# A change to a kernel

A Trainium2 kernel in Tile. Each change is traced through the code before it is run; then its result is given, and at the end why.

## The reference

~~~python
import numpy as np
import jax
import jax.numpy as jnp
def _softmax(x, axis=-1):
    return jax.nn.softmax(x, axis=axis)
def _gelu(x):
    return jax.nn.gelu(x, approximate=True)
def _silu(x):
    return jax.nn.silu(x)
def _sigmoid(x):
    return jax.nn.sigmoid(x)
def _layernorm(x, axis=-1, eps=1e-5):
    m = jnp.mean(x, axis=axis, keepdims=True)
    v = jnp.var(x, axis=axis, keepdims=True)
    return (x - m) / jnp.sqrt(v + eps)
def _scatter_add(tgt, idx, src, axis=0):
    return tgt.at[idx].add(src)
def _segment_sum(src, seg, n):
    return jax.ops.segment_sum(src, seg, n)
kernel_name = 'mk_conv_preact_d2_conv_nhwc512_b660c7'
def setup_inputs(seed: int = 0):
    np.random.seed(seed)
    _w = jnp.asarray
    def _rec_inputs():
        import jax
        import jax.numpy as jnp
        _gk = jax.random.key(seed)
        x = -0.0002928 + 1 * jax.random.normal(jax.random.fold_in(_gk, 1), (8, 32, 32, 512), jnp.float32)
        return x
    x = _rec_inputs()
    def _L0_conv_setup():
        import jax, jax.numpy as jnp
        import numpy as np
        DIM = 512
        HEAD_DIM = 32
        NUM_HEADS = DIM // HEAD_DIM
        SCALE = HEAD_DIM ** (-0.5)
        key = jax.random.key(seed)
        k1, k2, k3 = jax.random.split(key, 3)
        B, H, W, C = (8, 32, 32, DIM)
        x = jax.random.normal(k1, (B, H, W, C), dtype=jnp.float32)
        w_qkv = jax.random.normal(k2, (C, 3 * C), dtype=jnp.float32) * C ** (-0.5)
        w_proj = jax.random.normal(k3, (C, C), dtype=jnp.float32) * C ** (-0.5)
        b_proj = jnp.zeros((C,), dtype=jnp.float32)
        return {'x': x, 'w_qkv': w_qkv, 'w_proj': w_proj, 'b_proj': b_proj}
    _L0_conv_all = _L0_conv_setup()
    _L0_conv_in = {k: v for k, v in _L0_conv_all.items() if k in ('w_qkv', 'w_proj', 'b_proj', )}
    del _L0_conv_all
    def _L1_conv_setup():
        import jax, jax.numpy as jnp
        import numpy as np
        NUM_HEADS = 4
        KEY_DIM = 128
        def rel_to_abs(rel):
            B, heads, L, ww, dim = rel.shape
            flat = rel.reshape(B, heads, L, ww * (2 * ww - 1))[:, :, :, ww - 1:-1]
            return flat.reshape(B, heads, L, ww, 2 * (ww - 1))[..., :ww]
        def relative_logits(pos_q, pos_emb_w, pos_emb_h):
            q_w = jnp.transpose(pos_q, (0, 3, 1, 2, 4))
            rel_w = jnp.einsum('bhxyd,dr->bhxyr', q_w, pos_emb_w)
            rel_w = rel_to_abs(rel_w)
            q_h = jnp.transpose(pos_q, (0, 3, 2, 1, 4))
            rel_h = jnp.einsum('bhyxd,dr->bhyxr', q_h, pos_emb_h)
            rel_h = rel_to_abs(rel_h)
            rel_h = jnp.transpose(rel_h, (0, 1, 3, 2, 4))
            return rel_w[:, :, :, :, None, :] + rel_h[:, :, :, :, :, None]
        key = jax.random.key(seed)
        ks = jax.random.split(key, 7)
        B, H, W, C = (8, 32, 32, 512)
        emb = NUM_HEADS * KEY_DIM
        stddev = KEY_DIM ** (-0.5)
        return {'x': jax.random.normal(ks[0], (B, H, W, C), jnp.float32), 'Wq': jax.random.normal(ks[1], (C, emb), jnp.float32) * 0.02, 'Wk': jax.random.normal(ks[2], (C, emb), jnp.float32) * 0.02, 'Wv': jax.random.normal(ks[3], (C, emb), jnp.float32) * 0.02, 'Wo': jax.random.normal(ks[4], (emb, emb), jnp.float32) * 0.02, 'pos_emb_w': jax.random.normal(ks[5], (KEY_DIM, 2 * W - 1), jnp.float32) * stddev, 'pos_emb_h': jax.random.normal(ks[6], (KEY_DIM, 2 * H - 1), jnp.float32) * stddev}
    _L1_conv_all = _L1_conv_setup()
    _L1_conv_in = {k: v for k, v in _L1_conv_all.items() if k in ('Wq', 'Wk', 'Wv', 'Wo', 'pos_emb_w', 'pos_emb_h', )}
    del _L1_conv_all
    return {
        "x": x,
        "L0_conv_w_qkv": _L0_conv_in["w_qkv"],
        "L0_conv_w_proj": _L0_conv_in["w_proj"],
        "L0_conv_b_proj": _L0_conv_in["b_proj"],
        "L1_conv_Wq": _L1_conv_in["Wq"],
        "L1_conv_Wk": _L1_conv_in["Wk"],
        "L1_conv_Wv": _L1_conv_in["Wv"],
        "L1_conv_Wo": _L1_conv_in["Wo"],
        "L1_conv_pos_emb_w": _L1_conv_in["pos_emb_w"],
        "L1_conv_pos_emb_h": _L1_conv_in["pos_emb_h"],
    }
def reference(x, L0_conv_w_qkv, L0_conv_w_proj, L0_conv_b_proj, L1_conv_Wq, L1_conv_Wk, L1_conv_Wv, L1_conv_Wo, L1_conv_pos_emb_w, L1_conv_pos_emb_h):
    import jax
    import jax.numpy as jnp
    def _L0_conv_ref(x, w_qkv, w_proj, b_proj):
        import jax, jax.numpy as jnp
        import numpy as np
        DIM = 512
        HEAD_DIM = 32
        NUM_HEADS = DIM // HEAD_DIM
        SCALE = HEAD_DIM ** (-0.5)
        B, H, W, C = x.shape
        N = H * W
        xt = x.reshape(B, N, C)
        qkv = xt @ w_qkv
        qkv = qkv.reshape(B, N, 3, NUM_HEADS, HEAD_DIM)
        qkv = jnp.transpose(qkv, (2, 0, 3, 1, 4))
        q, k, v = (qkv[0], qkv[1], qkv[2])
        attn = jnp.einsum('bhid,bhjd->bhij', q * SCALE, k)
        attn = jax.nn.softmax(attn, axis=-1)
        out = jnp.einsum('bhij,bhjd->bhid', attn, v)
        out = jnp.transpose(out, (0, 2, 1, 3)).reshape(B, N, C)
        out = out @ w_proj + b_proj
        return out.reshape(B, H, W, C)
    def _L1_conv_ref(x, Wq, Wk, Wv, Wo, pos_emb_w, pos_emb_h):
        import jax, jax.numpy as jnp
        import numpy as np
        NUM_HEADS = 4
        KEY_DIM = 128
        def rel_to_abs(rel):
            B, heads, L, ww, dim = rel.shape
            flat = rel.reshape(B, heads, L, ww * (2 * ww - 1))[:, :, :, ww - 1:-1]
            return flat.reshape(B, heads, L, ww, 2 * (ww - 1))[..., :ww]
        def relative_logits(pos_q, pos_emb_w, pos_emb_h):
            q_w = jnp.transpose(pos_q, (0, 3, 1, 2, 4))
            rel_w = jnp.einsum('bhxyd,dr->bhxyr', q_w, pos_emb_w)
            rel_w = rel_to_abs(rel_w)
            q_h = jnp.transpose(pos_q, (0, 3, 2, 1, 4))
            rel_h = jnp.einsum('bhyxd,dr->bhyxr', q_h, pos_emb_h)
            rel_h = rel_to_abs(rel_h)
            rel_h = jnp.transpose(rel_h, (0, 1, 3, 2, 4))
            return rel_w[:, :, :, :, None, :] + rel_h[:, :, :, :, :, None]
        B, hh, ww, C = x.shape
        heads, kd = (NUM_HEADS, KEY_DIM)
        L = hh * ww
        scale = 1.0 / jnp.sqrt(jnp.asarray(kd, x.dtype))
        q = x @ Wq * scale
        attn_q = q.reshape(B, L, heads, kd).transpose(0, 2, 1, 3)
        pos_q = q.reshape(B, hh, ww, heads, kd)
        k = (x @ Wk).reshape(B, L, heads, kd).transpose(0, 2, 3, 1)
        v = (x @ Wv).reshape(B, L, heads, kd).transpose(0, 2, 1, 3)
        scores = attn_q @ k
        pos = relative_logits(pos_q, pos_emb_w, pos_emb_h)
        scores = scores + pos.reshape(B, heads, L, L)
        attn = jax.nn.softmax(scores, axis=-1)
        out = attn @ v
        out = out.transpose(0, 2, 1, 3).reshape(B, hh, ww, heads * kd)
        return out @ Wo
    def _gn(v, G=32, eps=1e-5):
        B_, H_, W_, C_ = v.shape
        g = v.reshape(B_, H_, W_, G, C_ // G)
        m = jnp.mean(g, axis=(1, 2, 4), keepdims=True)
        s = jnp.var(g, axis=(1, 2, 4), keepdims=True)
        return ((g - m) / jnp.sqrt(s + eps)).reshape(v.shape)
    def _ln_c(v, eps=1e-6):
        m = jnp.mean(v, axis=-1, keepdims=True)
        s = jnp.var(v, axis=-1, keepdims=True)
        return (v - m) / jnp.sqrt(s + eps)
    def _ln_t(v, eps=1e-5):
        m = jnp.mean(v, axis=-1, keepdims=True)
        s = jnp.var(v, axis=-1, keepdims=True)
        return (v - m) / jnp.sqrt(s + eps)
    def _to_tokens(v):
        B_, H_, W_, C_ = v.shape
        return v.reshape(B_, H_ * W_, C_)
    def _from_tokens(t, like):
        return t.reshape(like.shape)
    x = x + _L0_conv_ref(_gn(x), L0_conv_w_qkv, L0_conv_w_proj, L0_conv_b_proj)
    x = x + _L1_conv_ref(_gn(x), L1_conv_Wq, L1_conv_Wk, L1_conv_Wv, L1_conv_Wo, L1_conv_pos_emb_w, L1_conv_pos_emb_h)
    return x
~~~

## The kernel

This version passes the check below. Parts that the changes do not touch are left out, as marked.

~~~python
import math
from contextlib import ExitStack, nullcontext
import concourse.bass as bass
import concourse.tile as tile
from concourse import mybir
from concourse.masks import make_identity
from concourse._compat import with_exitstack
F32 = mybir.dt.float32
F32R = mybir.dt.float32r
I32 = mybir.dt.int32
AF = mybir.ActivationFunctionType
ALU = mybir.AluOpType
AX = mybir.AxisListType
PSUM = bass.MemoryType.PSUM
P = 128
GROUP_CHANNELS = 16
GN_EPS = 1e-5
SUM_BOUND = 1e20
BLOCKS = 8
# ... lines 20 to 35 left out
):
    nc = tc.nc
    B, IH, IW, C = x.shape
    N = IH * IW
    CC = C // P
    NT = N // P
    NB = 512
    NH = N // NB
    D0 = 32
    H1, D1 = 4, 128
    HB = P // D0
    xf = x.rearrange("b h w c -> b (h w) c")
    of = out.rearrange("b h w c -> b (h w) c")
    consts = ctx.enter_context(tc.tile_pool(name="consts", bufs=1))
    mem = ctx.enter_context(tc.tile_pool(name="mem", bufs=1))
    small = ctx.enter_context(tc.tile_pool(name="small", bufs=1))
    psum = ctx.enter_context(tc.tile_pool(name="psum", bufs=1, space=PSUM))
    dram = ctx.enter_context(
        tc.tile_pool(name="scratch", bufs=1, space=bass.MemoryType.DRAM)
    )
    def block(name, shape=None, dtype=F32):
        return mem.tile(shape or [P, CC, N], dtype, tag="block", name=name, bufs=BLOCKS)
    def chunks(block):
        return [block[:, i, :] for i in range(CC)]
    def bank(name, shape=None):
        return psum.tile(shape or [P, NB], F32, tag="bank", name=name, bufs=3)
    ident = consts.tile([P, P], F32, tag="ident", name="ident")
    make_identity(nc, ident)
    ones = consts.tile([P, P], F32, tag="ones", name="ones")
    nc.gpsimd.memset(ones, 1.0)
    bproj_sb = consts.tile([P, CC], F32, tag="bproj_sb", name="bproj_sb")
    with nc.allow_non_contiguous_dma(reason="512 values, once"):
        nc.gpsimd.dma_start(bproj_sb, b_proj.rearrange("(cc p) -> p cc", p=P))
    pw_sb = consts.tile([P, 2 * IW - 1], F32, tag="pw_sb", name="pw_sb")
# ... lines 70 to 76 stand in the diff
        for u in range(4):
            rows = slice(32 * u, 32 * u + 32)
            eye = ident[rows, rows]
            eye = eye.unsqueeze(2) if u % 2 else eye.unsqueeze(1)
            nc.vector.tensor_copy(sel[rows], eye.to_broadcast([32, IH, IW]))
    sel_flat = sel.rearrange("p x y -> p (x y)")
    n_checks = B * (CC + H1) * NH
    checks = consts.tile([P, n_checks], F32, tag="checks", name="checks")
    check_at = [0]
# ... lines 86 to 92 stand in the diff
            self.w = w.rearrange("(cc p) n -> p cc n", p=P)[:, :, col0 : col0 + NB]
        def fetch(self, queue):
            t = self.t = block(f"prep_{self.name}")
            whole = t[:, : CC // 2, :].rearrange("p a (b n) -> p (a b) n", n=NB)
            queue.dma_start(whole, self.w)
        def add_up(self, engine, store, keep=False):
            t = self.t
            whole = t[:, : CC // 2, :].rearrange("p a (b n) -> p (a b) n", n=NB)
            sums = t[:, CC // 2 :, :].rearrange("p a (b c n) -> p (a b) c n", c=HC, n=HN)
# ... lines 102 to 106 left out
            d = dram.tile([P, 4, HC, HN], F32, tag="sums", name=f"ws_{self.name}", bufs=8)
            store.dma_start(d, sums)
            self.t = d
            self.kept = (whole, sums) if keep else None
        def factor(self, i):
            return [
                lambda w, t: quarter(w, 11),
                lambda w, t: quarter(w, 21),
                lambda w, t: quarter(w, 22),
                lambda w, t: t[:, 3],
                lambda w, t: t[:, 0],
# ... lines 118 to 124 stand in the diff
            self.tiles = {}
            self.at = -1
            for i in ORDER:
                self.load(0, i)
        def load(self, n, i):
            if n >= len(self.plan):
                return
            m, rows, u = self.plan[n]
            if rows and u == 1:
                self.tiles[n, i] = self.tiles[n - 1, i]
                return
            got = []
            src = m.factor(i)
            if m.kept:
                got = [src[:, c, :] if rows else src[:, c, u * P : (u + 1) * P] for c in range(HC)]
                if i == ORDER[-1] and (u == 1 or rows):
                    m.kept = None
            elif rows:
                for c in range(HC):
                    t = mem.tile([P, HN], F32, tag="w", name=f"w_{m.name}_{n}_{i}_{c}", bufs=16)
                    nc.sync.dma_start(t, src[:, c, :])
                    got.append(t)
            else:
                t = mem.tile([P, HC, P], F32, tag="w", name=f"w_{m.name}_{n}_{i}", bufs=16)
                nc.sync.dma_start(t, src[:, :, u * P : (u + 1) * P])
                got = [t[:, c, :] for c in range(HC)]
            self.tiles[n, i] = got
        def unit(self, m, rows, u):
            self.at += 1
            assert self.plan[self.at] == (m, rows, u)
        def take(self, i):
            got = self.tiles.pop((self.at, i)) if self.plan[self.at][2] else self.tiles[self.at, i]
# ... lines 157 to 169 stand in the diff
            nc.sync.dma_start(xT[cc], kept[cc])
        return xT
    def by_blocks(dram_rows, at):
        return dram_rows.rearrange("(t j) c -> j t c", j=32)[:, :, at : at + 32]
    def load_blocks(b, cc, h):
        xs = mem.tile([P, NB // 32, 32], F32, tag="row", name=f"xs_{b}_{cc}_{h}", bufs=3)
        for a in range(P // 32):
            nc.sync.dma_start(
                xs[32 * a : 32 * a + 32],
                by_blocks(xf[b, h * NB : (h + 1) * NB, :], cc * P + 32 * a),
# ... lines 180 to 197 stand in the diff
                total, src.rearrange("p (g k) -> p g k", k=GROUP_CHANNELS), axis=AX.X, op=ALU.add
            )
            nc.vector.tensor_scalar(
                out.rearrange("p (g k) -> p g k", k=GROUP_CHANNELS),
                total.unsqueeze(2).to_broadcast([P, 2, GROUP_CHANNELS]),
                1.0 / GROUP_CHANNELS,
                None,
                op0=ALU.mult,
            )
        turned = small.tile([P, 32], F32, tag="turned", name=f"turned_{name}")
        with tc.issue_after(after().ins) if after is not None else nullcontext():
            nc.vector.transpose(turned, mv)
        avg = small.tile([P, 2, 32], F32, tag="avg", name=f"avg_{name}")
        averages(avg[:, 0, :], turned, 0)
        nc.vector.tensor_sub(turned, turned, avg[:, 0, :])
        nc.vector.tensor_mul(turned, turned, turned)
# ... lines 214 to 238 stand in the diff
        for g in range(P // 32):
            columns = slice(32 * g, 32 * g + 32)
            ins = nc.tensor.matmul(
# ... lines 242 to 245 left out
                stop=stop,
                skip_group_check=open_sum,
            )
# ... lines 249 to 268 stand in the diff
                for c in range(HC):
                    by_columns(out, w[c], f[:, c, :], start and c == 0, c == HC - 1, True)
            else:
                for t in range(2):
                    for c in range(HC):
                        by_columns(
                            out[:, t * HN : (t + 1) * HN],
                            f[:, c, (2 * u + t) * P : (2 * u + t + 1) * P],
                            w[c],
                            start and c == 0 and t == 0,
                            c == HC - 1,
                            True,
                        )
            stream.ahead(i)
        x = bank(f"x_{name}")
        product(x, 0, True)
# ... lines 285 to 290 stand in the diff
        nc.vector.tensor_add(a, y, p1)
        sink.early(p1, a)
        yield HC
        product(x, 1, False)
        sink.c11(x)
        yield HC
        product(y, 4, False)
        b = snapshot("es1", f"b_{name}")
# ... lines 299 to 317 stand in the diff
            self.dst, self.shape = dst, shape
        def early(self, p1, a):
# ... lines 320 to 322 left out
        def c11(self, x):
            nc.scalar.copy(self.dst[0][0], self.shape(x))
        def c12(self, y, p1):
            nc.vector.tensor_add(self.dst[1][0], self.shape(y), self.shape(p1))
        def c21(self, z, a):
            nc.vector.tensor_add(self.dst[0][1], self.shape(z), self.shape(a))
        def c22(self, b, p7):
            s = self.shape
            nc.gpsimd.tensor_tensor(self.dst[1][1], s(b), s(p7), op=ALU.add)
    class Onto:
        def __init__(self, dst, bias=None, then=lambda n, h: None):
            self.dst, self.bias, self.then = dst, bias, then
        def gather(self, n, h, t):
            part = self.dst[n][h]
            nc.gpsimd.tensor_tensor(part, part, t, op=ALU.add)
        def add(self, n, h, t):
            part = self.dst[n][h]
            if self.bias is None:
                nc.vector.tensor_add(part, t, part)
            else:
                nc.vector.scalar_tensor_tensor(
                    part, t, self.bias[n], part, op0=ALU.add, op1=ALU.add
                )
            self.then(n, h)
        def early(self, p1, a):
            self.gather(1, 0, p1)
            self.gather(0, 1, a)
        def middle(self, b):
            self.gather(1, 1, b)
        def c11(self, x):
            self.add(0, 0, x)
        def c12(self, y, p1):
            self.add(1, 0, y)
        def c21(self, z, a):
            self.add(0, 1, z)
        def c22(self, b, p7):
            self.add(1, 1, p7)
    def halves(x, u):
        return [[x[n * HC + u][:, h * NB : (h + 1) * NB] for h in range(NH)] for n in range(2)]
    def project_T(fs, m, y, name, units=(0, 1)):
# ... lines 363 to 369 stand in the diff
                for n in range(2)
            ]
            stream.unit(m, True, u)
            yield from seven(
                fs,
                u,
# ... lines 376 to 382 stand in the diff
        nc.scalar.copy(su, acc_sums)
        turned = mem.tile([P, NB], F32, tag="rec", name=f"tu_{name}", bufs=2)
        nc.vector.transpose(turned, su)
        few = turned.rearrange("p (t c) -> p t c", c=32)[:, :, 0]
        rec = mem.tile([P, NB // 32], F32, tag="few", name=f"rc_{name}", bufs=2)
        nc.vector.reciprocal(rec, few)
        at = check_at[0]
        check_at[0] += 1
        nc.vector.tensor_tensor_reduce(
# ... lines 392 to 394 left out
            op0=ALU.add,
# ... lines 396 to 405 left out
    def attention_0(q, k, v, b):
        steps = [(m, h, j) for m in (0, 2, 1, 3) for h in range(NH) for j in range(NT)]
        state = {}
        def front(m, h, j):
            name = f"0_{b}_{m}_{h}_{j}"
            ps = psum.tile([P, HB, NB], F32, tag="ps", name=f"ps_{name}", bufs=1)
            for i in range(2):
                some = slice(64 * i, 64 * i + 64)
                for r in range(HB):
                    rows = slice(r * D0, (r + 1) * D0)
                    nc.tensor.matmul(
                        ps[some, r, :],
                        k[m][rows, j * P + 64 * i : j * P + 64 * i + 64],
                        q[m][rows, h * NB : (h + 1) * NB],
# ... lines 420 to 422 left out
            e = mem.tile([P, HB, NB], F32, tag="e0", name=f"e_{name}", bufs=2)
            nc.scalar.activation(e, ps, AF.Exp, scale=D0 ** -0.5)
            return e
        def back(m, h, j, e):
# ... lines 427 to 431 left out
            for r in range(HB):
                c0 = (m * HB + r) * D0
                nc.tensor.matmul(
# ... lines 435 to 438 left out
                    stop=(j == NT - 1),
                )
            if j == 1:
                state["esum"] = mem.tile([P, HB, NB], F32, tag="es0", name=f"es_{name}", bufs=1)
# ... lines 443 to 447 left out
            nc.scalar.copy(q[m][:, h * NB : (h + 1) * NB], acc)
# ... lines 449 to 462 left out
        for at in steps:
            if "ended" in state:
                finish(*state.pop("ended"))
            e = front(*at)
            if pending is not None:
                back(*pending)
            pending = (*at, e)
            yield 2
        back(*pending)
        yield 1
        finish(*state.pop("ended"))
    def position_logits(q, posT, b):
        qv = q.rearrange("p h (x y) -> p h x y", y=IW)
        by_y = posT.rearrange("p h (x s r) -> p r s h x", r=2, s=IW // 2)
        by_x = posT.rearrange("p h (s r y) -> p r s h y", r=2, s=IH // 2)
        G = NB // (IW * H1)
        for t in range(IW // (2 * G)):
            pp = bank(f"pp_{b}_{t}", [P, G, H1, 32])
# ... lines 481 to 498 left out
            for r in range(2):
                for u, view in enumerate((by_y, by_x)):
                    view = view[:, r, t * G : (t + 1) * G]
                    rows = slice(64 * r + 32 * u, 64 * r + 32 * u + 32)
                    rests = slice(64 * (1 - r) + 32 * u, 64 * (1 - r) + 32 * u + 32)
                    nc.scalar.copy(view[rows], pp[rows])
                    parts.append((view[rests], pp[rows], view[rows].bitcast(F32)))
            yield -2
            for i, (rest, logits, greater) in enumerate(parts):
                nc.vector.tensor_sub(rest, logits, greater)
# ... lines 509 to 515 stand in the diff
            ps = bank(f"ps_{name}")
            keys = slice(j * P, (j + 1) * P)
            queries = slice(c * NB, (c + 1) * NB)
            nc.tensor.matmul(ps, k[h][:, keys], q[:, h, queries], start=True, stop=False)
            nc.tensor.matmul(ps, sel_flat[:, keys], posT[:, h, queries], start=False, stop=True)
            e = mem.tile([P, NB], F32, tag="e1", name=f"e_{name}", bufs=3)
            nc.scalar.activation(e, ps, AF.Exp, scale=1.0 / math.sqrt(D1))
            return e
        def back(h, c, j, e):
            name = f"1_{b}_{h}_{c}_{j}"
            if j == 0:
                state["acc"] = bank(f"acc_{name}")
                state["first"] = e
            acc = state["acc"]
            nc.tensor.matmul(
# ... lines 531 to 534 left out
                stop=(j == NT - 1),
            )
            if j == 1:
                state["esum"] = mem.tile([P, NB], F32, tag="es1", name=f"es_{name}", bufs=2)
# ... lines 539 to 541 left out
            if j < NT - 1:
                return
            nc.scalar.copy(q[:, h, c * NB : (c + 1) * NB], acc)
            state["ended"] = (h, c, state["esum"])
        def finish(h, c, esum):
            name = f"1_{b}_{h}_{c}"
            su = bank(f"sums_{name}")
# ... lines 549 to 551 left out
        for at in steps:
            e = front(*at)
            ended = state.pop("ended", None)
            if pending is not None:
                back(*pending)
            pending = (*at, e)
            if ended is not None:
                finish(*ended)
            yield 0
        back(*pending)
        yield 0
        finish(*state.pop("ended"))
    def load(b, st):
        x = xT = None
        parts = [(cc, h) for cc in range(CC) for h in range(NH)]
        ahead = [load_blocks(b, *parts[i]) for i in range(2)]
        for i, (cc, h) in enumerate(parts):
            xs = ahead.pop(0)
            if i + 2 < len(parts):
                ahead.append(load_blocks(b, *parts[i + 2]))
            if h == 0:
                yield 0
            if x is None:
                x = block(f"x0T_{b}")
                xT = chunks(x)
            nc.vector.transpose(xT[cc][:, h * NB : (h + 1) * NB], xs)
# ... lines 578 to 585 stand in the diff
        rows = block("x_rows", [P, NT, C])
        for t in range(NT):
            queue = nc.scalar if t % 2 else nc.sync
            queue.dma_start(rows[:, t, :], xf[0, t * P : (t + 1) * P, :])
        WV0.fetch(nc.sync)
        x = block("x0T_0")
        xT = chunks(x)
        for h in range(NH):
# ... lines 594 to 596 left out
            else:
                banks = [bank(f"turned_1_{cc}") for cc in range(CC - 1)]
                banks.append(psum.tile([P, NB], F32, tag="acc", name="turned_1", bufs=1))
            for t in range(NT // NH):
                for cc in range(CC):
                    nc.tensor.transpose(
                        banks[cc][:, t * P : (t + 1) * P],
                        rows[:, h * (NT // NH) + t, cc * P : (cc + 1) * P],
                        ident,
# ... lines 606 to 622 stand in the diff
        st["v"] = block("v0_0", [P, NT, C])
        yield from project_rows(fs, WV0, st["v"], "v0_0")
        st["q0"] = block("q0_0")
        st["q"] = chunks(st["q0"])
        st["k"] = chunks(block("k0_0"))
        yield from project_T(fs, WQ0, st["q"], "q0_0", (0,))
        yield from project_T(fs, WK0, st["k"], "k0_0", (0,))
    def rest_of_first(st):
# ... lines 631 to 637 stand in the diff
        yield from project_T(fs, WQ0, st["q"], f"q0_{b}")
        st["k"] = chunks(block(f"k0_{b}"))
# ... lines 640 to 661 stand in the diff
        yield from project_T(fs, WQ1, chunks(q), f"q1_{b}")
        posT = block(f"posT_{b}", dtype=F32R)
        k = chunks(block(f"k1_{b}"))
        v = block(f"v1_{b}", [P, NT, C])
        keys_and_values = chain(
# ... lines 667 to 682 stand in the diff
                ot = mem.tile([P, NB], F32, tag="row", name=f"ot_{b}_{m}_{h}", bufs=3)
                nc.vector.transpose(ot, xT[m][:, h * NB : (h + 1) * NB])
                ot = ot.rearrange("p (t i) -> p t i", i=32)
                for a in range(P // 32):
                    queue = nc.scalar if b == B - 1 and a % 2 else nc.sync
                    queue.dma_start(
                        by_blocks(of[b, h * NB : (h + 1) * NB, :], m * P + 32 * a),
                        ot[32 * a : 32 * a + 32],
# ... lines 691 to 697 stand in the diff
            if at >= start and (at - start) % gap in places:
                cost += next(side, 0)
            yield cost
        yield from side
    def run(part):
        for _ in part:
            pass
    def side_by_side(first, rest, total):
        steps = CC * NH * NT + 1
        done = 0
        at = 0
        for _ in first:
            at += 1
            while done * steps < total * at:
                cost = next(rest, None)
                if cost is None:
                    done = total * steps
                    break
                done += cost
        run(rest)
    def chain(*parts):
        for part in parts:
            yield from part
    def marked():
        in_place[0] = True
        return
        yield
    def later(part, *args):
        yield from part(*args)
    PRODUCT = 2 * len(ORDER) * HC
    SECOND = 3 * PRODUCT - 8
    ALONE = 4
# ... lines 730 to 732 left out
    def units(m, rows=False):
        return [(m, rows, u) for u in range(2)]
# ... lines 735 to 749 left out
    for m in (WQ0, WK0):
        m.fetch(nc.sync)
# ... lines 752 to 754 left out
    def other_sums():
        for m in (WP, WQ1, WK1, WV1, WO):
            m.fetch(nc.gpsimd)
            m.add_up(nc.gpsimd, nc.gpsimd)
            yield 0
    def at_once(do):
        do()
        return
        yield
    run(before_first(states[0]))
    for b in range(B + 1):
        rest, total = [], 0
        s = [None] * 2 + states + [None] * 2
# ... lines 768 to 797 stand in the diff
            side_by_side(attention_0(here["q"], here["k"], here["v"], b), chain(*rest), total)
        else:
            run(chain(*rest))
    run(after_1(B - 1, states[B - 1]))
    worst = small.tile([P, 1], F32, tag="worst", name="worst")
    nc.vector.tensor_reduce(worst, checks, axis=AX.X, op=ALU.max)
    bad = small.tile([P, 1], F32, tag="bad", name="bad")
    nc.vector.tensor_scalar(bad, worst, SUM_BOUND, None, op0=ALU.is_gt)
    pf = bank("pf", [P, 1])
    nc.tensor.matmul(pf, ones, bad, start=True, stop=True)
    nc.vector.tensor_copy(flag, pf)
def both_paths(tc: tile.TileContext, *args: bass.AP):
    with tc.tile_pool(name="verdict", bufs=1) as verdict:
# ... lines 811 to 830 left out
):
    nc = tc.nc
    B, IH, IW, C = x.shape
    N = IH * IW
    CC = C // P
    NT = N // P
    NB = 512
    NH = N // NB
    H0, D0 = 16, 32
    H1, D1 = 4, 128
    HB = P // D0
    xf = x.rearrange("b h w c -> b (h w) c")
    of = out.rearrange("b h w c -> b (h w) c")
    consts = ctx.enter_context(tc.tile_pool(name="g_consts", bufs=1))
    big = ctx.enter_context(tc.tile_pool(name="g_big", bufs=5))
    work = ctx.enter_context(tc.tile_pool(name="g_work", bufs=2))
    small = ctx.enter_context(tc.tile_pool(name="g_small", bufs=4))
# ... lines 848 to 850 left out
    def load_weight(w, name, chunks=1):
        t = consts.tile([P, CC, w.shape[1]], F32, tag=name, name=name)
# ... lines 853 to 885 left out
    neg_half = consts.tile([P, CC], F32, tag="neg_half", name="neg_half")
    nc.gpsimd.memset(neg_half, -0.5)
    sel = consts.tile([P, IH, IW], F32, tag="sel", name="sel")
    for q in range(4):
        rows = slice(32 * q, 32 * q + 32)
# ... lines 891 to 907 left out
        xT = big.tile([P, CC, N], F32, tag="big", name="g_xT")
# ... lines 909 to 924 left out
    def group_norm(xT, name):
        mv = small.tile([P, CC, 2], F32, tag="mv", name=f"mv_{name}")
        for cc in range(CC):
            st = small.tile([P, NH, 6], F32, tag="st", name=f"st_{name}_{cc}")
            for h in range(NH):
                nc.vector.bn_stats(st[:, h, :], xT[:, cc, h * NB : (h + 1) * NB])
            nc.vector.bn_aggr(mv[:, cc, :], st.rearrange("p h s -> p (h s)"))
        pm = ps_a.tile([P, CC], F32, tag="pa", name=f"pm_{name}")
        nc.tensor.matmul(pm, gavg, mv[:, :, 0], start=True, stop=True)
        mean = small.tile([P, CC], F32, tag="mean", name=f"mean_{name}")
        nc.vector.tensor_copy(mean, pm)
        off = small.tile([P, CC], F32, tag="off", name=f"off_{name}")
        nc.vector.tensor_sub(off, mv[:, :, 0], mean)
        nc.vector.tensor_mul(off, off, off)
        nc.vector.tensor_add(off, off, mv[:, :, 1])
        pv = ps_a.tile([P, CC], F32, tag="pa", name=f"pv_{name}")
        nc.tensor.matmul(pv, gavg, off, start=True, stop=True)
        var = small.tile([P, CC], F32, tag="var", name=f"var_{name}")
        nc.vector.tensor_scalar_add(var, pv, GN_EPS)
        rstd = small.tile([P, CC], F32, tag="rstd", name=f"rstd_{name}")
        nc.gpsimd.tensor_tensor(rstd, var, neg_half, op=ALU.pow)
        xn = big.tile([P, CC, N], F32, tag="big", name=f"xn_{name}")
        for cc in range(CC):
            nc.vector.tensor_scalar(
                xn[:, cc, :],
                xT[:, cc, :],
                mean[:, cc : cc + 1],
                rstd[:, cc : cc + 1],
                op0=ALU.subtract,
                op1=ALU.mult,
            )
        return xn
# ... lines 957 to 971 left out
    def project_rows(xn, w, col0, name):
        y = big.tile([P, NT, C], F32, tag="big", name=name)
        for t in range(NT):
            pa = ps_a.tile([P, C], F32, tag="pa", name=f"pa_{name}_{t}")
            for cc in range(CC):
                nc.tensor.matmul(
                    pa,
                    xn[:, cc, t * P : (t + 1) * P],
                    w[:, cc, col0 : col0 + C],
                    start=(cc == 0),
                    stop=(cc == CC - 1),
                )
            evacuate(y[:, t, :], pa)
        return y
# ... lines 986 to 989 left out
        nc.scalar.activation(e, ps, AF.Exp, bias=nmax, scale=1.0, accum_out=rsum)
# ... lines 991 to 998 left out
    def attention_0(qT, kT, v, b):
# ... lines 1000 to 1002 left out
        def front(m, it, p):
            name = f"0_g_{m}_{it}_{p}"
            if p == 0:
                state[m, it] = (
                    small.tile([P, HB], F32, tag="rsum", name=f"rs_{name}"),
# ... lines 1008 to 1025 left out
        def back(m, it, p, es):
# ... lines 1027 to 1056 left out
        for at in pairs:
# ... lines 1058 to 1063 left out
    def position_logits(qT, b):
        posT = work.tile([P, H1 // 2, N], F32, tag="posT", name=f"posT_g", bufs=1)
        qv = qT.rearrange("p (i e) (x y) -> p e i x y", e=2, y=IW)
        by_y = posT.rearrange("p i (x y) -> p y i x", y=IW)
        by_x = posT.rearrange("p i (x y) -> p x i y", y=IW)
        G = NB // (IW * H1 // 2)
        for t in range(IW // G):
            pp = ps_a.tile([P, G, H1 // 2, 32], F32, tag="pa", name=f"pp_g_{t}")
            for g in range(G):
                s = t * G + g
                for e in range(2):
                    nc.tensor.matmul(
                        pp[64 * e : 64 * e + 32, g],
                        pw_sb[:, IW - 1 - s : 2 * IW - 1 - s],
                        qv[:, e, :, :, s],
                        start=True,
                        stop=True,
                    )
                    nc.tensor.matmul(
                        pp[64 * e + 32 : 64 * e + 64, g],
                        ph_sb[:, IH - 1 - s : 2 * IH - 1 - s],
                        qv[:, e, :, s, :],
                        start=True,
                        stop=True,
                    )
            for q in range(4):
                rows = slice(32 * q, 32 * q + 32)
                view = by_x if q % 2 else by_y
                if t % 2:
                    nc.scalar.copy(view[rows, t * G : (t + 1) * G], pp[rows])
                else:
                    nc.vector.tensor_copy(view[rows, t * G : (t + 1) * G], pp[rows])
        return posT
    def attention_1(qT, kT, v, posT, b):
        aoT = big.tile([P, CC, N], F32, tag="big", name=f"ao1_g")
        QT = 2
        steps = [(h, it) for h in range(H1) for it in range(NT)]
        state = {}
        def front(h, it):
            name = f"1_g_{h}_{it}"
            if it % QT == 0:
                state[h, it // QT] = (
                    small.tile([P, QT], F32, tag="rsum", name=f"rs_{name}"),
# ... lines 1107 to 1110 left out
            rows = slice(64 * (h % 2), 64 * (h % 2) + 64)
# ... lines 1112 to 1121 left out
        def back(h, it, e):
# ... lines 1123 to 1146 left out
            q0 = (it - QT + 1) * P
# ... lines 1148 to 1150 left out
        for at in steps:
# ... lines 1152 to 1157 left out
    def one_batch(b):
        xT = load_transposed(b)
# ... lines 1160 to 1181 left out
        posT = position_logits(qT, b)
# ... lines 1183 to 1217 left out
def kernel(**inputs):
# ... lines 1219 to 1223 left out
    for name in _INS:
        a = np.ascontiguousarray(inputs[name])
        arrays[f"in_{name}"] = a
        args.append(
            nc.dram_tensor(f"in_{name}", a.shape, mybir.dt.from_np(a.dtype), kind="ExternalInput").ap()
        )
    args.append(nc.dram_tensor("out_0", arrays["in_x"].shape, F32, kind="ExternalOutput").ap())
# ... lines 1231 to 1234 left out
~~~

## The check

Each version is built for the chip and then run in the instruction-level simulator with its race detector on. The run must end, and the outputs must be finite and agree with the reference within bounds. A version can fail by a data race, a semaphore race, a deadlock, NaN or inf, wrong values, a read of memory that it has not written, or a refusal by the build. The simulator fills memory that was never written with NaN and refuses most reads of bytes that still belong to an earlier tile. Tile gives a tile its slot at its first write; tiles of one tag take their slots in the order in which the code first writes them, while other ready work may be reordered; a deadlock over slots is found when the kernel is built. The race detector takes semaphore waits and drains, with what follows from them, as order. Queue order serves between TensorE's matmuls and transposes, except in the row-tile case below; on another engine it does not order a compute instruction's write after an earlier compute instruction's read, whatever the distance. It also counts as data races, when nothing orders them, two engines on one PSUM bank and 32-partition quadrant, reads included; two matmuls from different row tiles of one tiling mode into one bank and quadrant; and two Pool instructions in which different Q7 cores both read or both write the same 16 partitions, the cores being counted from each operand's start partition. A wait on an engine's compute instruction covers its earlier compute instructions. Most reads of SBUF or PSUM bytes last written under another tensor's name are refused, padding included.

## Change 1, to the kernel above

~~~diff
--- before.py
+++ after.py
@@ -70,7 +70,7 @@
     nc.gpsimd.dma_start(pw_sb, pos_w)
     ph_sb = consts.tile([P, 2 * IH - 1], F32, tag="ph_sb", name="ph_sb")
     nc.gpsimd.dma_start(ph_sb, pos_h)
-    neg_half = consts.tile([P, CC], F32, tag="neg_half", name="neg_half")
+    neg_half = consts.tile([P, CC // 2], F32, tag="neg_half", name="neg_half")
     nc.gpsimd.memset(neg_half, -0.5)
     sel = consts.tile([P, IH, IW], F32R, tag="sel", name="sel")
     def fill_sel():
@@ -86,7 +86,7 @@
     HC, HN = CC // 2, NB // 2
     def quarter(w, i):
         k, n = i // 10 - 1, i % 10 - 1
-        return w[:, k * HC : (k + 1) * HC, n * HN : (n + 1) * HN]
+        return w[:, k::2, n * HN : (n + 1) * HN]
     class Matrix:
         def __init__(self, w, col0, name):
             self.name = name
@@ -118,7 +118,7 @@
                 lambda w, t: t[:, 1],
                 lambda w, t: t[:, 2],
             ][i](*(self.kept or (self.w, self.t)))
-    ORDER = [0, 5, 1, 4, 6, 2, 3]
+    ORDER = [0, 6, 5, 1, 4, 3, 2]
     class Stream:
         def __init__(self, plan):
             self.plan = plan
@@ -157,13 +157,11 @@
             return got
         def ahead(self, i):
             self.load(self.at + 1, i)
-    def put_away(xT, name):
-        kept = []
-        for cc in range(CC):
+    def put_away(st, xT, half, name):
+        for cc in (half, half + 2):
             d = dram.tile([P, N], F32, tag="kept", name=f"d_{name}_{cc}", bufs=4 * CC)
             nc.sync.dma_start(d, xT[cc])
-            kept.append(d)
-        return kept
+            st.setdefault("kept", {})[cc] = d
     def fetch(kept, x):
         xT = chunks(x)
         for cc in range(CC):
@@ -180,18 +178,20 @@
             )
         return xs.rearrange("p t i -> p (t i)")
     def statistics(st, xT, cc, name):
-        if "mv" not in st:
-            st["mv"] = small.tile([P, 32], F32, tag="mv", name=f"mv_{name}", bufs=2)
-            nc.gpsimd.memset(st["mv"], 0.0)
+        mv = f"mv{cc % 2}"
+        if mv not in st:
+            st[mv] = small.tile([P, 32], F32, tag=mv, name=f"{mv}_{name}", bufs=2)
+            nc.gpsimd.memset(st[mv], 0.0)
         s = small.tile([P, NH, 6], F32, tag="st", name=f"st_{name}_{cc}", bufs=2)
         for h in range(NH):
             nc.vector.bn_stats(s[:, h, :], xT[cc][:, h * NB : (h + 1) * NB])
         nc.vector.bn_aggr(
-            st["mv"][:, : 2 * CC].rearrange("p (s c) -> p c s", c=CC)[:, cc, :],
+            st[mv][:, : 2 * HC].rearrange("p (s c) -> p c s", c=HC)[:, cc // 2, :],
             s.rearrange("p h s -> p (h s)"),
         )
-    def group_norm(st, xT, name, after=None):
-        mv = st.pop("mv")
+    def group_norm(st, xT, half, name, after=None):
+        name = f"{name}_{half}"
+        mv = st.pop(f"mv{half}")
         def averages(out, src, tag):
             total = small.tile([P, 2], F32, tag=f"total{tag}", name=f"total{tag}_{name}")
             nc.vector.tensor_reduce(
@@ -214,25 +214,24 @@
         averages(avg[:, 1, :], turned, 1)
         back = small.tile([P, 2, 32], F32, tag="back", name=f"back_{name}")
         nc.vector.transpose(back.rearrange("p a c -> p (a c)"), avg.rearrange("p a c -> p (a c)"))
-        mean = back[:, 0, :CC]
-        var = small.tile([P, CC], F32, tag="var", name=f"var_{name}")
+        mean = back[:, 0, :HC]
+        var = small.tile([P, HC], F32, tag="var", name=f"var_{name}")
         nc.vector.scalar_tensor_tensor(
-            var, back[:, 0, CC : 2 * CC], GN_EPS, back[:, 1, :CC], op0=ALU.add, op1=ALU.add
+            var, back[:, 0, HC : 2 * HC], GN_EPS, back[:, 1, :HC], op0=ALU.add, op1=ALU.add
         )
-        rstd = small.tile([P, CC], F32, tag="rstd", name=f"rstd_{name}")
+        rstd = small.tile([P, HC], F32, tag="rstd", name=f"rstd_{name}")
         nc.gpsimd.tensor_tensor(rstd, var, neg_half, op=ALU.pow)
         yield 0
-        for cc in range(CC):
+        for c in range(HC):
             nc.vector.tensor_scalar(
-                xT[cc],
-                xT[cc],
-                mean[:, cc : cc + 1],
-                rstd[:, cc : cc + 1],
+                xT[half + 2 * c],
+                xT[half + 2 * c],
+                mean[:, c : c + 1],
+                rstd[:, c : c + 1],
                 op0=ALU.subtract,
                 op1=ALU.mult,
             )
-            if cc % 2:
-                yield 0
+        yield 0
     in_place = [False]
     half_done = [None]
     def by_columns(out, weights, moving, start, stop, open_sum=False):
@@ -249,20 +248,28 @@
             if in_place[0]:
                 tc.keep_in_program_order(ins)
         in_place[0] = False
+    def forms_in_parts(x, name, got):
+        a11, a12 = x[:, 0::2, :NB], x[:, 1::2, :NB]
+        a21, a22 = x[:, 0::2, NB:], x[:, 1::2, NB:]
+        def form(i):
+            return mem.tile([P, HC, NB], F32, tag=f"form{i}", name=f"f{i}_{name}", bufs=1)
+        s3 = form(3)
+        nc.vector.tensor_sub(s3, a11, a21)
+        nc.vector.tensor_add(a21, a21, a22)
+        s2 = form(2)
+        nc.vector.tensor_sub(s2, a21, a11)
+        yield
+        s4 = form(4)
+        nc.vector.tensor_sub(s4, a12, s2)
+        got += [a11, a12, s4, a22, a21, s2, s3]
+        yield
     def forms(x, name):
-        a11, a12 = x[:, :HC, :NB], x[:, HC:, :NB]
-        a21, a22 = x[:, :HC, NB:], x[:, HC:, NB:]
-        s1, s2, s4 = [
-            mem.tile([P, HC, NB], F32, tag=f"form{i}", name=f"f{i}_{name}", bufs=1) for i in (1, 2, 4)
-        ]
-        nc.vector.tensor_add(s1, a21, a22)
-        nc.vector.tensor_sub(s2, s1, a11)
-        nc.vector.tensor_sub(a21, a11, a21)
-        nc.vector.tensor_sub(s4, a12, s2)
-        return [a11, a12, s4, a22, s1, s2, a21]
+        got = []
+        run(forms_in_parts(x, name, got))
+        return got
     def snapshot(tag, name):
         return mem.tile([P, NB], F32, tag=tag, name=name, bufs=3 if tag == "e1" else 2)
-    def seven(fs, u, rows, sink, name, hook=None):
+    def seven(fs, u, rows, sink, name, hook=iter(())):
         def product(out, i, start):
             w, f = stream.take(i), fs[i]
             if not rows:
@@ -285,6 +292,11 @@
         p1 = snapshot("e1", f"p1_{name}")
         nc.scalar.copy(p1, x)
         yield HC
+        z = bank(f"z_{name}")
+        product(z, 6, True)
+        p7 = snapshot("e1", f"p7_{name}")
+        nc.scalar.copy(p7, z)
+        yield HC
         y = bank(f"y_{name}")
         product(y, 5, True)
         a = snapshot("es1", f"a_{name}")
@@ -299,19 +311,14 @@
         half_done[0] = nc.vector.tensor_add(b, y, p1)
         sink.middle(b)
         yield HC
-        z = bank(f"z_{name}")
-        product(z, 6, True)
-        p7 = snapshot("e1", f"p7_{name}")
-        nc.scalar.copy(p7, z)
+        product(z, 3, False)
+        sink.c21(z, a)
+        sink.c22(b, p7)
+        next(hook, None)
         yield HC
         product(y, 2, False)
         sink.c12(y, p1)
-        if hook is not None:
-            hook()
-        yield HC
-        product(z, 3, False)
-        sink.c21(z, a)
-        sink.c22(b, p7)
+        next(hook, None)
         yield HC
     class Plain:
         def __init__(self, dst, shape=lambda t: t):
@@ -363,7 +370,7 @@
         for u in units:
             stream.unit(m, False, u)
             yield from seven(fs, u, False, Plain(halves(y, u)), f"{name}_{u}")
-    def project_rows(fs, m, y, name, hook=None):
+    def project_rows(fs, m, y, name, hook=iter(())):
         for u in range(2):
             dst = [
                 [y[:, h * (NT // 2) + 2 * u :, n * HN : (n + 1) * HN][:, :2] for h in range(NH)]
@@ -376,7 +383,7 @@
                 True,
                 Plain(dst, lambda t: t.rearrange("p (t n) -> p t n", n=HN)),
                 f"{name}_{u}",
-                hook if u else None,
+                hook if u else iter(()),
             )
     def normalise(dst, acc_sums, name):
         su = mem.tile([P, NB], F32, tag="rec", name=f"su_{name}", bufs=2)
@@ -509,7 +516,7 @@
                 if i % 2:
                     yield 0
     def attention_1(q, k, v, posT, b):
-        steps = [(h, c, j) for h in range(H1) for c in range(NH) for j in range(NT)]
+        steps = [(h, c, j) for h in (0, 2, 1, 3) for c in range(NH) for j in range(NT)]
         state = {}
         def front(h, c, j):
             name = f"1_{b}_{h}_{c}_{j}"
@@ -578,8 +585,9 @@
             if h == NH - 1:
                 statistics(st, xT, cc, f"0_{b}")
         yield 0
-        st["kept"] = put_away(xT, f"0_{b}")
-        yield from group_norm(st, xT, f"0_{b}")
+        for half in range(2):
+            put_away(st, xT, half, f"0_{b}")
+            yield from group_norm(st, xT, half, f"0_{b}")
         st["xn"] = forms(x, f"xn0_{b}")
         yield 0
     def load_first(st):
@@ -606,17 +614,18 @@
                     )
             for cc in range(CC):
                 part = xT[cc][:, h * NB : (h + 1) * NB]
-                if h == 0 or cc % 2:
+                if h == 0 or cc >= 2:
                     nc.scalar.copy(part, banks[cc])
                 else:
                     nc.vector.tensor_copy(part, banks[cc])
         idle = psum.tile([P, CC, NB], F32, tag="ps", name="idle", bufs=1)
         for t in range(6):
             nc.tensor.matmul(idle[:, t % CC, :], ident, rows[:, t, :], start=True, stop=True)
-        for cc in (1, 0, 3, 2):
-            statistics(st, xT, cc, "0_0")
-        st["kept"] = put_away(xT, "0_0")
-        run(group_norm(st, xT, "0_0"))
+        for half in range(2):
+            for cc in (half, half + 2):
+                statistics(st, xT, cc, "0_0")
+            put_away(st, xT, half, "0_0")
+            run(group_norm(st, xT, half, "0_0"))
         st["xn"] = forms(x, "xn0_0")
     def before_first(st):
         fs = st["xn"]
@@ -631,7 +640,7 @@
         fs = st.pop("xn")
         yield from project_T(fs, WQ0, st["q"], "q0_0", (1,))
         yield from project_T(fs, WK0, st["k"], "k0_0", (1,))
-    def before_0(b, st, hook=None):
+    def before_0(b, st, hook=iter(())):
         fs = st.pop("xn")
         st["q0"] = block(f"q0_{b}")
         st["q"] = chunks(st["q0"])
@@ -640,22 +649,22 @@
         yield from project_T(fs, WK0, st["k"], f"k0_{b}")
         st["v"] = block(f"v0_{b}", [P, NT, C])
         yield from project_rows(fs, WV0, st["v"], f"v0_{b}", hook)
-    def after_0(b, st, hook=None):
+    def after_0(b, st, hook=iter(())):
         fs = st.pop("ao0") if "ao0" in st else forms(st["q0"], f"ao0_{b}")
         x = st["x1"] = block(f"x1T_{b}")
-        xT = fetch(st["kept"], x)
+        xT = fetch(st.pop("kept"), x)
         for u in range(2):
             bias = [bproj_sb[:, n * HC + u : n * HC + u + 1] for n in range(2)]
             stream.unit(WP, False, u)
             yield from seven(
-                fs, u, False, Onto(halves(xT, u), bias), f"wp_{b}_{u}", hook if u else None
+                fs, u, False, Onto(halves(xT, u), bias), f"wp_{b}_{u}", hook if u else iter(())
             )
             for n in range(2):
                 statistics(st, xT, n * HC + u, f"1_{b}")
-    def norm_1(b, st, after=None):
+    def norm_1(b, st, half, after=None):
         xT = chunks(st["x1"])
-        st["kept"] = put_away(xT, f"1_{b}")
-        yield from group_norm(st, xT, f"1_{b}", after)
+        put_away(st, xT, half, f"1_{b}")
+        yield from group_norm(st, xT, half, f"1_{b}", after)
     def second(b, st):
         fs = forms(st.pop("x1"), f"xn1_{b}")
         q = st["ao"] = block(f"q1_{b}")
@@ -667,16 +676,18 @@
             project_T(fs, WK1, k, f"k1_{b}"), project_rows(fs, WV1, v, f"v1_{b}")
         )
         yield from woven(
-            keys_and_values, position_logits(q, posT, b), 2, len(ORDER), (0, 1, 2)
+            keys_and_values, position_logits(q, posT, b), 4, len(ORDER), (0, 1, 2)
         )
         st["at"] = (q, k, v, posT, b)
     def forms_1(b, st):
-        st["ao1"] = forms(st["ao"], f"ao1_{b}")
-    def after_1(b, st, hook=None):
+        got = []
+        yield from forms_in_parts(st["ao"], f"ao1_{b}", got)
+        st["ao1"] = got
+    def after_1(b, st, hook=iter(())):
         if "ao1" not in st:
-            forms_1(b, st)
+            run(forms_1(b, st))
         fs = st.pop("ao1")
-        xT = fetch(st["kept"], block(f"x2T_{b}"))
+        xT = fetch(st.pop("kept"), block(f"x2T_{b}"))
         for u in range(2):
             def put_out(n, h):
                 m = n * HC + u
@@ -691,7 +702,7 @@
                     )
             stream.unit(WO, False, u)
             yield from seven(
-                fs, u, False, Onto(halves(xT, u), then=put_out), f"wo_{b}_{u}", hook if u else None
+                fs, u, False, Onto(halves(xT, u), then=put_out), f"wo_{b}_{u}", hook if u else iter(())
             )
     def woven(main, side, start, gap, places=(0,)):
         for at, cost in enumerate(main):
@@ -768,30 +779,32 @@
         past, last, here, coming = s[b : b + 4]
         incoming = load(b + 1, coming) if coming is not None else iter(())
         def forms_0(b=b, st=here):
-            st["ao0"] = forms(st["q0"], f"ao0_{b}")
-        def forms_past(b=b, st=past):
-            forms_1(b - 2, st)
+            got = []
+            yield from forms_in_parts(st["q0"], f"ao0_{b}", got)
+            st["ao0"] = got
         if last is not None:
-            norm = norm_1(b - 1, last, (lambda: half_done[0]) if past is not None else None)
-            rest.append(after_0(b - 1, last, forms_past if past is not None else None))
             total += PRODUCT
             if past is not None:
-                rest.append(woven(later(after_1, b - 2, past), norm, 3, 3))
+                norms = chain(*(norm_1(b - 1, last, half, lambda: half_done[0]) for half in range(2)))
+                rest.append(after_0(b - 1, last, forms_1(b - 2, past)))
+                rest.append(woven(later(after_1, b - 2, past), norms, 4, 2))
                 total += PRODUCT
             else:
-                rest.append(chain([ALONE], (cost + ALONE for cost in norm), marked()))
-                total += 4 * ALONE
+                norms = [norm_1(b - 1, last, half) for half in range(2)]
+                rest.append(woven(after_0(b - 1, last), norms[0], len(ORDER) + 3, 2))
+                rest.append(chain([ALONE], (cost + ALONE for cost in norms[1]), marked()))
+                total += 3 * ALONE
             rest.append(later(second, b - 1, last))
             total += SECOND
             if here is not None and coming is None:
-                rest.append(at_once(forms_0))
+                rest.append(at_once(lambda: run(forms_0())))
                 total -= 4
             rest.append(woven(later(lambda st: attention_1(*st.pop("at")), last), incoming, 4, 6))
         else:
             rest.append(woven(rest_of_first(here), incoming, 0, 2))
             total += PRODUCT
         if coming is not None:
-            before = later(before_0, b + 1, coming, forms_0 if last is not None else None)
+            before = later(before_0, b + 1, coming, forms_0() if last is not None else iter(()))
             rest.append(before if last is not None else woven(before, other_sums(), 2, 7))
             total += 3 * PRODUCT - (PRODUCT // 2 if last is not None else 0)
         if here is not None:
~~~

### Trace

1. The hunks in order.
 - `neg_half` shrinks to `[P, CC // 2]`.
 - `quarter` takes weight chunks `k::2`.
 - `ORDER` becomes `[0, 6, 5, 1, 4, 3, 2]`.
 - `put_away`, `statistics` and `group_norm` work on one half: chunks `half` and `half + 2`, tags `mv0` and `mv1`, dict `kept`.
 - `forms_in_parts` is a new generator; tag `form3` replaces `form1`, and S1 is written over `a21`.
 - `seven` moves product 6 to second place and makes two `next(hook, None)` calls.
 - `attention_1` takes heads `(0, 2, 1, 3)`.
 - `load`, `load_first` and `norm_1` loop over halves.
 - `after_0` and `after_1` pop `kept`; `forms_1` and `forms_0` become generators.
 - The main loop reweaves norms and passes generators as hooks.

2. `quarter` against the forms. The left blocks are `x[:, 0::2, :NB]` and `x[:, 1::2, :NB]`, so contraction half 0 is chunks 0 and 2. Weight rows `k::2` with k = 0 are chunks 0 and 2 as well. Column slices `n * HN` are unchanged, so output chunk `n * HC + u` keeps its place. The body of `add_up` is left out. The pairing agrees in the printed lines.

3. Half statistics. Chunk cc goes to `mv{cc % 2}`, column `cc // 2`; viewed `(s c)` with c = 2, means sit in columns 0-1 and variances in 2-3. `group_norm` reads `back[:, 0, :HC]` and `back[:, 0, HC : 2 * HC]`, which are those columns. `rstd`, `var` and `neg_half` are all `[P, 2]`. Each `mv` is memset whole before the 32-column transpose reads it. Is chunk 2 ready when half 0 runs early? In `after_0`, u = 0 finishes chunks 0 and 2, then calls `statistics` for both. The woven start is `len(ORDER) + 3` = 10, past the seven yields of u = 0. That order is kept in trace order, and Tile tracks the data.

4. `kept`: `put_away` fills keys 0, 2, then 1, 3. `fetch` reads `kept[cc]` for cc 0 to 3 after `st.pop("kept")`, and `norm_1` refills an empty dict. Every key is written before its read.

5. Algebra of the forms. S3 = a11 - a21 is taken before `a21` is overwritten by a21 + a22; S2 = S1 - a11; S4 = a12 - S2. The list `[a11, a12, s4, a22, a21, s2, s3]` matches the old index meanings. One complete pass is right. It must run exactly once per block, because it destroys `a21`.

6. Order and banks in `seven`. Live banks are x after product 0, x and z after 6, then x, z and y after 5; x ends at product 1. Tag `bank` has 3 slots. `position_logits` now starts at at = 4, after product 1 (at = 3), and takes steps 4, 5, 6 of each seven, so one slot is free for `pp`. A sums bank from `attention_0`'s `finish` at the three-bank moment would be a concern; those lines are left out, so nothing rests on it.

7. Do the hook's form tiles collide with the forms being consumed? The first `next` comes after products 6, 5, 1, 4 and 3, so old `form3` and `form2` have had their readers written; `form4` is used by product 2 and rewritten at the second `next`. Each slot is requested after its last reader in code order.

8. Does the hook finish within the calls given to it? The hook `forms_0()` reaches `seven` only for u = 1 of `project_rows`, so it receives two `next` calls.
 - First `next`: S3, S1 into `a21`, S2, stopping at the first `yield`.
 - Second `next`: S4, `got += [...]`, stopping at the second `yield`.
 - `st["ao0"] = got` stands after `yield from forms_in_parts(...)` and needs a third `next`.

 No printed line gives a third: `before_0` ends after `project_rows`, and nothing else holds the generator. So `"ao0"` is never set by the hook.

9. First trip, b = 0: `last` is None, so the hook is `iter(())` and nothing is touched. b = 1: `last` = states[0], `here` = states[1], `coming` = states[2]; the hook rewrites the `a21` part of `states[1]["q0"]` as a21 + a22. b = 2: `after_0(1, ...)` runs `fs = st.pop("ao0") if "ao0" in st else forms(st["q0"], ...)`. The key is absent, so `forms` runs again on the changed block. S3 becomes a11 - (a21 + a22), and S1 becomes a21 + 2·a22. No assertion stops this.

10. The effect is the product with A21 replaced by A21 + A22. C21 and C22, the second 512 tokens, gain an extra A22·B11 and A22·B12 respectively. That is an error as large as the projection itself, added into `x1` for batch 1, and it recurs for later middle batches.

11. `forms_1` has the same shape. `after_0(b - 1, last, forms_1(b - 2, past))` gives two `next` calls; `st["ao1"] = got` is not reached. `after_1` then sees `"ao1" not in st` and calls `run(forms_1(b, st))`, transforming `st["ao"]` a second time. The final `after_1(B - 1, ...)` has no hook and runs once correctly. At b = 7, `at_once(lambda: run(forms_0()))` exhausts its generator, so that block is right too.

12. Could the repeated forms stop the build or run first? The second `form3`, `form2` and `form4` tiles follow the first in code order, and the abandoned tiles have no later readers, so their slots free up. Reads of `q0` are of bytes written under that same name. All values are finite. The remaining accesses are ordered by Tile.

13. The certain fault is the pair in steps 8 and 11: in-place forms applied twice because the result is stored one `next` too late. It holds on every schedule. The unseen sums bank is only a possibility. The forecast is a run that ends with finite outputs, whose batches from 1 onward differ from the reference in the second half of the tokens.

Verdict before the run: it gives wrong values (chance of passing: 4 in 100).

### Result

The version gave wrong values.

~~~text
output 0 (8, 32, 32, 512): relative error 2.985e-02 (under 2e-2 is asked for); farthest at (4, 26, 18, 27): -1.0484633445739746 for -0.7698081731796265
~~~

## Trying a fix

Steps 8 and 11 found it. The message's 2.985e-02 exceeds 2e-2, and its farthest point, batch 4, row 26, column 18, is token 850 of a middle batch, in the doubly transformed half. The second `next` must store `ao0` and `ao1`; dropping the trailing `yield` serves both.

~~~diff
--- before.py
+++ after.py
@@ -263,5 +263,4 @@
         nc.vector.tensor_sub(s4, a12, s2)
         got += [a11, a12, s4, a22, a21, s2, s3]
-        yield
     def forms(x, name):
         got = []
~~~

The second `next` now computes S4, fills `got`, returns into `forms_0` or `forms_1` and stores the list, so neither `after_0` nor `after_1` calls the forms again. `run` still exhausts the generator elsewhere. The form tiles now live from the hook to the next projection, as in the passing kernel, with fewer tiles per tag. A slot or scheduling fault hidden by the repeated forms is the remaining risk, and it looks small. Chance of passing: 91 in 100.

The patched version passed the check.

The patched version passed the check; it was not run on a chip. The run confirms that the trailing `yield` kept both lists from being stored, and that no further fault shows under this check. The patch cures the fault and gives up no part of the change: S3, S1 and S2 still come at the first `next`, S4 at the second. Handing each hook a third `next` would be another place to mend. The remark on fewer tiles per tag holds only beside the failing version: each pass of the forms takes one tile per tag, as in the kernel above.

## Why change 1 failed

The deciding rule is Python's generator semantics, seen in the code: a statement behind the last `yield` runs only when the generator is resumed once more. Before the change the hook was a plain call, `hook()`, that stored its result at once, so the fallback in `after_0` and `after_1` never met a transformed block. The fault lies in the program's arithmetic, so a chip would give wrong values too (not run).

The trace in hindsight. The forecast was right. Step 8 decided it by counting two `next` calls against two yields and a store behind the second; step 11 found the same in `forms_1`.

Step 1, "`load`, `load_first` and `norm_1` loop over halves", is false for `norm_1`: it takes one `half`, and the main loop calls it once for each.

Step 10, "an error as large as the projection itself", is false: the extra is one block product beside two, about 0.7 of it for blocks of similar size.

Step 13, "batches from 1 onward differ from the reference in the second half of the tokens", is false. The hook spoils `ao0` for batches 1 to 6 and `ao1` for batches 0 to 6, so batch 0 is hit at b = 2 and batch 7 is right. In batches 1 to 6 the wrong `x1` also reaches the first half through the second attention.

Steps 2 and 6 left `add_up` and a sums bank open on omitted lines; the pass of the patched version closes both as far as this check sees.

To carry over. When a one-shot hook becomes a generator that is advanced a fixed number of times, count the resumptions against its yields and see whether the statement after the last yield runs. Do so above all when the body overwrites its input and a fallback repeats it.
